# A change to a kernel

A Trainium2 kernel in raw Bass. Each change is traced through the code before it is run; then its result is given, and at the end why.

## The inputs

The reference program's inputs, by name, type and shape:

~~~text
x: float32 [32, 128, 128]
ctx_1024: float32 [32, 128, 128]
g_xattn: float32 [4]
g_ffn: float32 [4]
L0_xattn_Wq: float32 [128, 1024]
L0_xattn_bq: float32 [1024]
L0_xattn_Wk: float32 [128, 1024]
L0_xattn_bk: float32 [1024]
L0_xattn_Wv: float32 [128, 1024]
L0_xattn_bv: float32 [1024]
L0_xattn_Wo: float32 [1024, 128]
L0_xattn_bo: float32 [128]
L0_ffn_gate_w: float32 [8, 128]
L0_ffn_w1: float32 [8, 128, 128]
L0_ffn_b1: float32 [8, 128]
L0_ffn_w2: float32 [8, 128, 128]
L0_ffn_b2: float32 [8, 128]
L0_ffn_w3: float32 [8, 128, 128]
L0_ffn_b3: float32 [8, 128]
L0_ffn_sw1: float32 [256, 128]
L0_ffn_sw2: float32 [256, 128]
L0_ffn_sw3: float32 [128, 256]
L1_xattn_igate_kernel: float32 [384, 4]
L1_xattn_igate_bias: float32 [4]
L1_xattn_fgate_kernel: float32 [384, 4]
L1_xattn_fgate_bias: float32 [4]
L1_xattn_rms_scale: float32 [32]
L1_ffn_gate_w: float32 [8, 128]
L1_ffn_lb_bias: float32 [8]
L1_ffn_expert_gate_w: float32 [8, 64, 128]
L1_ffn_expert_up_w: float32 [8, 64, 128]
L1_ffn_expert_down_w: float32 [8, 128, 64]
L1_ffn_shared_gate_w: float32 [128, 128]
L1_ffn_shared_up_w: float32 [128, 128]
L1_ffn_shared_down_w: float32 [128, 128]
L2_xattn_ln_m_g: float32 [128]
L2_xattn_ln_m_b: float32 [128]
L2_xattn_ln_l_g: float32 [128]
L2_xattn_ln_l_b: float32 [128]
L2_xattn_Wq: float32 [128, 1024]
L2_xattn_Wkv: float32 [128, 2048]
L2_xattn_Wout: float32 [1024, 128]
L2_ffn_router_w: float32 [8, 128]
L2_ffn_router_b: float32 [8]
L2_ffn_fc1_w: float32 [8, 512, 128]
L2_ffn_fc1_b: float32 [8, 512]
L2_ffn_fc2_w: float32 [8, 128, 512]
L2_ffn_fc2_b: float32 [8, 128]
L2_ffn_layer_scale: float32 [8, 128]
L3_xattn_Wq: float32 [128, 128]
L3_xattn_Wk: float32 [128, 128]
L3_ffn_ln1_weight: float32 [128]
L3_ffn_ln1_bias: float32 [128]
L3_ffn_ln2_weight: float32 [128]
L3_ffn_ln2_bias: float32 [128]
L3_ffn_qkv_weight: float32 [192, 128]
L3_ffn_proj_weight: float32 [128, 128]
L3_ffn_router_weight: float32 [128, 8]
L3_ffn_moe_w1: float32 [8, 128, 256]
L3_ffn_moe_w2: float32 [8, 256, 128]
~~~

## The kernel

This version passes the check below. Parts that the changes do not touch are left out, as marked.

~~~python
from contextlib import ExitStack
import numpy as np
import concourse.bass as bass
from concourse import mybir
F32 = mybir.dt.float32
BF16 = mybir.dt.bfloat16
ALU = mybir.AluOpType
ACT = mybir.ActivationFunctionType
AX = mybir.AxisListType
ds = bass.ds
P = 128
NB = 32
# ... lines 13 to 16 left out
BANK = 512
LN_EPS = 1e-5
class Chain:
    def __init__(self, eng, sem, base=0):
        self.eng, self.sem, self.base, self.n = eng, sem, base, 0
# ... lines 22 to 27 left out
def wait_apart(eng, sem):
    eng.sem_inc(sem, 1)
def per_row(ap, n):
    return ap.unsqueeze(2).to_broadcast([ap.shape[0], ap.shape[1], n])
# ... lines 32 to 46 left out
    def sb(self, name, shape, dt=F32):
        return self.ctx.enter_context(self.nc.sbuf_tensor(f"{self.name}_{name}", shape, dt))
    def ps(self, name, shape, dt=F32):
        return self.ctx.enter_context(self.nc.psum_tensor(f"{self.name}_{name}_ps", shape, dt))
    def sem(self, name):
        sem = self.sem_ctx.enter_context(self.nc.semaphore(f"{self.name}_{name}"))
        if self.sem_ctx is not self.ctx:
            self.stage.sems.append(sem)
        return sem
# ... lines 56 to 63 left out
        for sem in last:
# ... lines 65 to 76 left out
    def wait(self, eng):
        eng.wait_ge(self.arrived, 16 * len(self.loads))
class KeysAhead:
# ... lines 80 to 92 left out
    def take(self, act, i):
# ... lines 94 to 97 left out
        act.activation(self.kept[i % n][:, :], self.banks[i % len(self.banks)][:, :], ACT.Copy).then_inc(self.taken, 1)
# ... lines 99 to 254 left out
def normalise(nc, k, name, source="x", twice=False, gain=None, shift=None, gate_w=None, logits=None, arriving=None,
              fetch=(), gains=None, attended=None):
    with ExitStack() as ctx:
# ... lines 258 to 283 left out
        with nc.Block() as block:
# ... lines 285 to 383 left out
            def _(act):
# ... lines 385 to 402 left out
                def take(g):
                    act.wait_ge(turned, g + 1)
                    place = k.cols[:, g * BANK:(g + 1) * BANK]
                    if gain is None:
                        act.activation(place, turned_ps[g % BANKS][:, :], ACT.Copy).then_inc(evacuated, 1)
# ... lines 408 to 441 left out
def normalise_measured(nc, k, name, twice=False, gain=None, shift=None, keep_rows=False, gate_w=None, columns=None,
# ... lines 443 to 447 left out
    with ExitStack() as ctx:
# ... lines 449 to 464 left out
        with nc.Block() as block:
# ... lines 466 to 532 left out
            def _(act):
# ... lines 534 to 543 left out
                def take(g):
# ... lines 545 to 551 left out
                    if gain is None:
                        act.activation(place, turned_cols, ACT.Copy).then_inc(evacuated, 1)
# ... lines 554 to 567 left out
def l0_attention(nc, k):
    H, DK = 16, 64
    C = H * DK // P
    SC = 1.0 / DK ** 0.5
    BODY, LAST_LAG = 2, 2
    LOOPS = (NB - 1 - LAST_LAG) // BODY
    with ExitStack() as ctx:
# ... lines 575 to 580 left out
        v = [s.sb(f"v{i}", [P, H, DK]) for i in two]
        probs = [s.sb(f"probs{i}", [P, H, P]) for i in two]
# ... lines 583 to 585 left out
        nm = s.sb("nm", [P, H])
        sums, inv = ([s.sb(f"{n}{i}", [P, H]) for i in two] for n in ("sums", "inv"))
# ... lines 588 to 591 left out
        (s_mm, v_mm, q_mm, k_mm, av_mm, y_mm, nm_ready, probs_done, v_out, q_ready,
         k_ready, inv_ready, v_ready, o_ready, x_done, bo_added, bq_ready, bo_ready) = (s.sem(n) for n in (
             "s_mm", "v_mm", "q_mm", "k_mm", "av_mm", "y_mm", "nm_ready",
             "probs_done", "v_out", "q_ready", "k_ready", "inv_ready", "v_ready", "o_ready", "x_done", "bo_added",
# ... lines 596 to 599 left out
        def wait(eng, sem, q, per_tile, value):
            n = q * (BODY * per_tile) + value
            if not isinstance(q, int) or n >= 1:
                eng.wait_ge(sem, n)
        def schedule(eng, steps):
            def run(q, c):
                for step, behind in steps:
                    if not isinstance(q, int) or 0 <= q * BODY + c - behind < NB:
                        step(q, c - behind)
            for c in range(-1, LAST_LAG):
                run(0, c)
            with eng.Fori(0, LOOPS) as q:
                for c in range(LAST_LAG, LAST_LAG + BODY):
                    run(q, c)
            for c in range(LAST_LAG, NB + LAST_LAG - LOOPS * BODY):
                run(LOOPS, c)
        def tile(q, c):
            return (q * BODY + c) % NB
        with nc.Block() as block:
            zero_last_stage(block, k)
            @block.sync
            def _(sp):
# ... lines 622 to 625 left out
                schedule(sp, [(load, -1)])
            @block.tensor
            def _(pe):
# ... lines 629 to 649 left out
                def scores(q, c):
                    wait(pe, q_ready, q, 2, 2 * (c + 1))
                    wait(pe, k_ready, q, 2, 2 * (c + 1))
                    wait(pe, probs_done, q, H, H * c)
# ... lines 654 to 660 left out
                def apply(half):
                    def run(q, c):
                        if half == 0:
                            wait(pe, probs_done, q, H, H * (c + 1))
                            wait(pe, v_ready, q, 1, c + 1)
                        if half == 0:
                            wait(pe, x_done, q, 1, c)
                        else:
                            wait(pe, o_ready, q, 2, 2 * c)
# ... lines 670 to 676 left out
                def output(q, c):
                    wait(pe, o_ready, q, 2, 2 * (c + 1))
# ... lines 679 to 682 left out
                schedule(pe, [(scores, 0), (values, 0), (apply(0), 1), (apply(1), 1), (queries, -1), (keys, -1),
                              (output, 1)])
            @block.scalar
            def _(act):
                w.wait(act)
                def exps(half):
# ... lines 689 to 696 left out
                def take_output(half):
                    def run(q, c):
                        wait(act, av_mm, q, 2, 2 * c + half + 1)
                        act.activation(oT[:, 4 * half:4 * half + 4, :],
                                       av_ps[half][:, :].rearrange("p (c n) -> p c n", c=4), ACT.Copy).then_inc(o_ready, 1)
# ... lines 702 to 709 left out
                schedule(act, [(exps(0), 0), (take_output(0), 1), (exps(1), 0), (take_output(1), 1), (take_keys, -1)])
            @block.gpsimd
            def _(pool):
# ... lines 713 to 718 left out
                def scale_values(q, c):
                    wait(pool, v_out, q, 2, 2 * (c + 1))
                    wait(pool, inv_ready, q, 1, c + 1)
                    pool.tensor_tensor(v[c % 2][:, :, :], v[c % 2][:, :, :], per_row(inv[c % 2][:, :], DK), ALU.mult
                                       ).then_inc(v_ready, 1)
                schedule(pool, [(add_bias, 0), (scale_values, 0)])
            @block.vector
            def _(dve):
# ... lines 727 to 745 left out
                def take_queries(q, c):
                    for half in two:
                        wait(dve, q_mm, q, 2, 2 * c + half + 1)
                        dve.scalar_tensor_tensor(out=qT[:, 4 * half:4 * half + 4, :],
                                                 in0=proj[half][:, :].rearrange("p (c n) -> p c n", c=4), scalar=SC,
                                                 in1=per_row(bq_scaled[:, 4 * half:4 * half + 4], P),
                                                 op0=ALU.mult, op1=ALU.add).then_inc(q_ready, 1)
                def invert(q, c):
                    wait(dve, probs_done, q, H, H * (c + 1))
                    wait(dve, v_ready, q, 1, c - 1)
                    dve.reciprocal(inv[c % 2][:, :], sums[c % 2][:, :]).then_inc(inv_ready, 1)
                def add_output(q, c):
# ... lines 758 to 760 left out
                    dve.scalar_tensor_tensor(out=xt, in0=av_ps[0][:, 0:D], scalar=k.tg[:, 0:1], in1=xt,
                                             op0=ALU.mult, op1=ALU.add).then_inc(x_done, 1)
                def measure(q, c):
                    wait(dve, x_done, q, 1, c + 1)
                    dve.bn_stats(k.stats[:, ds(tile(q, c), 1), :].rearrange("p o s -> p (o s)"),
                                 k.x[:, ds(tile(q, c), 1), :].rearrange("p o d -> p (o d)")).then_inc(k.measured, 1)
                schedule(dve, [(maxima(0), 0), (add_output, 2), (take_values(0), 0), (maxima(1), 0), (take_values(1), 0),
                               (take_queries, -1), (invert, 0), (measure, 2)])
def top_two(link, dve, k, p, rest, eq, first, best, sel):
    for i, src in enumerate((p, rest)):
        link(dve.tensor_reduce(best[i][:, :], src[:, :, :], AX.X, ALU.max))
        link(dve.tensor_tensor(eq[:, :, :], src[:, :, :], per_row(best[i][:, :], E), ALU.is_equal))
        link(dve.tensor_tensor(eq[:, :, :], eq[:, :, :], per_group(k.rank[:, :], NB), ALU.mult))
        link(dve.tensor_reduce(first[:, :], eq[:, :, :], AX.X, ALU.max))
        link(dve.tensor_tensor(sel[i][:, :, :], eq[:, :, :], per_row(first[:, :], E), ALU.is_equal))
# ... lines 776 to 778 left out
def l0_mixture(nc, k):
# ... lines 780 to 783 left out
    AHEAD = 4
    with ExitStack() as ctx:
# ... lines 786 to 822 left out
        with nc.Block() as block:
# ... lines 824 to 973 left out
            def _(act):
# ... lines 975 to 977 left out
                def sum_ahead(g):
                    act.wait_ge(x2_mm, g + 1)
                    act.activation(acc[g][:, :], x2_ps[g % 2][:, :], ACT.Copy).then_inc(ahead_summed, 1)
                for g in range(AHEAD):
                    for c in range(SH):
# ... lines 983 to 990 left out
                        act.activation(x3[c][:, :], x3_ps[n % 2][:, :], ACT.Copy).then_inc(x3_kept, 1)
# ... lines 992 to 1018 left out
            def _(dve):
                link = Chain(dve, chain)
                link(dve.tensor_reduce(red[:, :], k.logits[:, :, :], AX.X, ALU.max))
                dve.tensor_tensor(p[:, :, :], k.logits[:, :, :], per_row(red[:, :], E), ALU.subtract).then_inc(shifted, 1)
# ... lines 1023 to 1025 left out
                link(dve.tensor_tensor(p[:, :, :], p[:, :, :], per_row(red[:, :], E), ALU.mult))
# ... lines 1027 to 1090 left out
def l1_gates(nc, k):
    NH = 4
# ... lines 1093 to 1235 left out
def l1_attention(nc, k):
    NH, HD = 4, 32
    SC = HD ** -0.5
    PAIRS = NB // 2
    with ExitStack() as ctx:
# ... lines 1241 to 1250 left out
        den, inv, ss, rs = ([s.sb(f"{n}{i}", [P, 2 * NH]) for i in two] for n in ("den", "inv", "ss", "rs"))
        hid, sq, scaled = ([s.sb(f"{n}{i}", [P, 2 * NH, HD]) for i in two] for n in ("hid", "sq", "scaled"))
        s_ps = s.ps("s", [P, NH, BANK])
        o_ps = [s.ps(f"o{i}", [P, BANK]) for i in two]
# ... lines 1255 to 1261 left out
        (w_in, filled, made, scale_made, v_ready, m_masked, s_mm, av_mm, d_ready, c_ready, den_step, hid_ready, sq_ready,
         summed, var_ready, rs_ready, weighed, scaled_ready, x_done) = (s.sem(n) for n in (
             "w_in", "filled", "made", "scale_made", "v_ready", "m_masked", "s_mm", "av_mm", "d_ready", "c_ready", "den_step",
             "hid_ready", "sq_ready", "summed", "var_ready", "rs_ready", "weighed", "scaled_ready", "x_done"))
# ... lines 1266 to 1276 left out
        with nc.Block() as block:
# ... lines 1278 to 1340 left out
            def _(pe):
# ... lines 1342 to 1350 left out
                def apply(n):
# ... lines 1352 to 1357 left out
                    for h in range(NH):
                        at = (j * NH + h) * (HD + 1)
                        ins = pe.matmul(o_ps[b % 2][:, at:at + HD + 1], c[n % 2][:, h, :], v_all[:, n, h, :],
# ... lines 1361 to 1386 left out
            def _(act):
                def take_ahead(job):
                    act.wait_ge(kv_mm, job + 1)
                    wait_slot(act, job)
                    act.activation(kept[job % SLOTS][:, :], kv_ps[job % 2][:, :], ACT.Copy).then_inc(act_kept, 1)
# ... lines 1392 to 1409 left out
            def _(dve):
# ... lines 1411 to 1423 left out
                def sums(b):
                    o = o_ps[b % 2][:, 0:2 * NH * (HD + 1)].rearrange("p (h d) -> p h d", h=2 * NH)
# ... lines 1426 to 1431 left out
                    dve.reciprocal(inv[i][:, :], den[i][:, :]).then_inc(den_step, 1)
# ... lines 1433 to 1435 left out
                    dve.tensor_tensor(hid[i][:, :, :], o[:, :, 0:HD], per_row(inv[i][:, :], HD), ALU.mult
# ... lines 1437 to 1445 left out
                def add(b):
# ... lines 1447 to 1449 left out
                    dve.tensor_tensor(scaled[i][:, :, :], scaled[i][:, :, :], per_row(rs[i][:, :], HD), ALU.mult
# ... lines 1451 to 1453 left out
                    dve.tensor_tensor(xt, xt, scaled[i][:, :, :], ALU.add).then_inc(x_done, 1)
                def measure(b):
                    dve.wait_ge(x_done, b + 1)
# ... lines 1457 to 1476 left out
def l1_mixture(nc, k):
    PAIRS, NC, RING = E // 2, E // 2 + 1, 4
    FIRST_KEYS, LATER_KEYS = 14, 3
    with ExitStack() as ctx:
# ... lines 1481 to 1511 left out
        with nc.Block() as block:
# ... lines 1513 to 1627 left out
            def _(act):
# ... lines 1629 to 1637 left out
                for g in range(NG):
                    act.wait_ge(mask_turned, g + 1)
                    act.activation(mask_rows[:, g * BANK:(g + 1) * BANK], y_ps[g % 2][0:E, :], ACT.Copy).then_inc(mask_taken, 1)
# ... lines 1641 to 1656 left out
            def _(dve):
# ... lines 1658 to 1668 left out
                link(dve.tensor_tensor(p[:, :, :], p[:, :, :], per_row(red[:, :], E), ALU.mult))
# ... lines 1670 to 1727 left out
def l2_attention(nc, k):
    H, DK, KV = 16, 64, 2 * P
    H8, Q4 = 8, 4
    SC = DK ** -0.5
    ROUNDS = NB * H // H8
    BODY, FIRST, LAST_LAG = 2, 4, 2
    LOOPS = (ROUNDS - 1 - FIRST) // BODY
    TILE = 1 / BODY
    two = range(2)
    with ExitStack() as ctx:
# ... lines 1738 to 1748 left out
        nm, sums, inv = ([[s.sb(f"{n}{i}{a}", [P, 2, 2]) for a in two] for i in two] for n in ("nm", "sums", "inv"))
# ... lines 1750 to 1752 left out
        (k_mm, q_mm, p_mm, v_mm, y_mm, s_mm, av_mm, k_ready, q_ready, p0_ready, p1_ready, v_ready, x_done,
         nm_ready, probs_done, inv_ready, scaled, t_ready, o_ready) = (s.sem(n) for n in (
             "k_mm", "q_mm", "p_mm", "v_mm", "y_mm", "s_mm", "av_mm", "k_ready", "q_ready", "p0_ready", "p1_ready",
             "v_ready", "x_done", "nm_ready", "probs_done", "inv_ready", "scaled", "t_ready", "o_ready"))
        def wait(eng, sem, q, per_round, value, most=None):
            n = q * int(BODY * per_round) + value
            if isinstance(q, int) and most is not None:
                n = min(n, most)
            if not isinstance(q, int) or n >= 1:
                eng.wait_ge(sem, n)
        def schedule(eng, steps):
            def run(q, c):
                for step, behind in steps:
                    if not isinstance(q, int) or 0 <= q * BODY + c - behind < ROUNDS:
                        step(q, c - behind)
            for c in range(-2, FIRST):
                run(0, c)
            with eng.Fori(0, LOOPS) as q:
                for c in range(FIRST, FIRST + BODY):
                    run(q, c)
            for c in range(FIRST, ROUNDS + LAST_LAG - LOOPS * BODY):
                run(LOOPS, c)
# ... lines 1775 to 1782 left out
        with nc.Block() as block:
            zero_last_stage(block, k)
            @block.sync
            def _(sp):
# ... lines 1787 to 1795 left out
                schedule(sp, [(load_keys, -2), (load_values, 0)])
            @block.gpsimd
            def _(pool):
                def scale(q, c, a):
                    wait(pool, inv_ready, q, 2, 2 * c + a + 1)
                    p = probs[c % 2][a]
                    pool.tensor_tensor(p[:, :, :], p[:, :, :],
                                       per_row(inv[c % 2][a][:, :, :].rearrange("p i o -> p (i o)"), KV), ALU.mult
# ... lines 1804 to 1808 left out
                schedule(pool, [(place_tile, 1), (part(scale, 0), 0), (part(scale, 1), 0)])
            @block.tensor
            def _(pe):
# ... lines 1812 to 1825 left out
                def apply(q, c):
# ... lines 1827 to 1830 left out
                    wait(pe, o_ready, q, 1, c)
# ... lines 1832 to 1839 left out
                def keys(q, c, a):
                    if a == 0:
                        wait(pe, x_done, q, 1, c - 3)
# ... lines 1843 to 1856 left out
                def turn_probs(q, c, a):
                    wait(pe, scaled, q, 2, 2 * c + a + 1)
                    for j in two:
                        if a == 1:
                            wait(pe, p1_ready if j else p0_ready, q, 2, 2 * c + 1)
                        elif last(q, c):
                            wait(pe, p1_ready if j else x_done, q, 1 + j, 2 * c if j else c - 1)
# ... lines 1864 to 1883 left out
                def output(q, c):
                    wait(pe, o_ready, q, 1, c + 1)
                    wait(pe, p0_ready, q, 2, 2 * (c + 2), most=2 * ROUNDS)
                    if isinstance(q, int) and q * BODY + c == ROUNDS - 1:
                        wait(pe, x_done, q, 1, c)
# ... lines 1889 to 1892 left out
                schedule(pe, [(scores, 0), (apply, 2), (part(keys, 0), -1), (queries, -1), (part(keys, 1), -1),
# ... lines 1894 to 1896 left out
            def _(act):
                def exps(a, odd):
# ... lines 1899 to 1906 left out
                def take_keys(q, c, a):
                    wait(act, k_mm, q, 2, 2 * c + a + 1)
                    wait(act, s_mm, q, 4, 4 * (c - 2) + 2 * (a + 1))
                    act.activation(kT[c % 2][:, 1, 2 * a:2 * a + 2, :], side[2 * a][:, 0:2 * P].rearrange("p (i s) -> p i s", i=2),
                                   ACT.Copy).then_inc(k_ready, 1)
                def take_p(q, c, a):
                    wait(act, p_mm, q, 4, 4 * c + 2 * a + 1)
                    wait(act, av_mm, q, 1, c)
                    act.activation(pT[a][0][:, :, :], side[0][:, :].rearrange("p (h s) -> p h s", h=Q4), ACT.Copy
                                   ).then_inc(p0_ready, 1)
                def take_output(q, c):
                    wait(act, av_mm, q, 1, c + 1)
                    wait(act, y_mm, q, 1, c)
                    act.activation(oT[:, :, :], av_ps[:, :].rearrange("p (i s) -> p i s", i=4), ACT.Copy
                                   ).then_inc(o_ready, 1)
                schedule(act, [(exps(0, 0), 0), (exps(0, 1), 0), (take_output, 2), (part(take_keys, 0), -1), (exps(1, 0), 0),
                               (part(take_keys, 1), -1), (part(take_p, 0), 1), (exps(1, 1), 0), (part(take_p, 1), 1)])
            @block.vector
            def _(dve):
# ... lines 1926 to 1937 left out
                def take_p(q, c, a):
# ... lines 1939 to 1947 left out
                def invert(q, c, a):
                    wait(dve, probs_done, q, H8, H8 * c + 4 * (a + 1))
                    dve.reciprocal(inv[c % 2][a][:, :, :], sums[c % 2][a][:, :, :]).then_inc(inv_ready, 1)
                def add_output(q, c):
                    wait(dve, y_mm, q, 1, c + 1)
                    wait(dve, x_done, q, 1, c)
                    xt = k.x[:, ds(tile(q, c), 1), :].rearrange("p o d -> p (o d)")
                    dve.scalar_tensor_tensor(out=xt, in0=side[0][:, 0:D], scalar=k.tg[:, 2:3], in1=xt,
                                             op0=ALU.mult, op1=ALU.add).then_inc(x_done, 1)
                def measure(q, c):
                    if c % 2:
                        wait(dve, x_done, q, 1, c + 1)
                        dve.bn_stats(k.stats[:, ds(tile(q, c), 1), :].rearrange("p o s -> p (o s)"),
                                     k.x[:, ds(tile(q, c), 1), :].rearrange("p o d -> p (o d)")).then_inc(k.measured, 1)
                schedule(dve, [(maxima, 0), (take_queries, -1), (part(invert, 0), 0), (part(take_p, 0), 1),
                               (part(take_values, 0), 1), (part(take_p, 1), 1), (part(take_values, 1), 1),
                               (part(invert, 1), 0), (add_output, 2), (measure, 2)])
def last_mixture(nc, k, name, gate, capacity, w):
    with ExitStack() as ctx:
        s = Space(nc, ctx, name, k)
        w1, w2 = w.w1, w.w2
        CH, OB = 2, 4
# ... lines 1970 to 1978 left out
        o_ps = [s.ps(f"o{i}", [P, BANK]) for i in range(OB)]
# ... lines 1980 to 1984 left out
        with nc.Block() as block:
# ... lines 1986 to 2002 left out
            def _(pe):
# ... lines 2004 to 2011 left out
                def output(g, u):
# ... lines 2013 to 2015 left out
                    for j in range(G4):
                        for i in range(CH):
                            ins = pe.matmul(o_ps[u % OB][:, j * D:(j + 1) * D], hidden[u % 2][:, i, j * P:(j + 1) * P],
# ... lines 2019 to 2056 left out
            def _(dve):
                link = Chain(dve, chain)
                link(dve.tensor_reduce(red[:, :], k.logits[:, :, :], AX.X, ALU.max))
                dve.tensor_tensor(p[:, :, :], k.logits[:, :, :], per_row(red[:, :], E), ALU.subtract).then_inc(shifted, 1)
# ... lines 2061 to 2063 left out
                link(dve.tensor_tensor(p[:, :, :], p[:, :, :], per_row(red[:, :], E), ALU.mult))
# ... lines 2065 to 2070 left out
                for i in range(2):
                    link(dve.tensor_tensor(eq[:, :, :] if i else rest[:, :, :], sel[i][:, :, :], per_row(best[i][:, :], E),
# ... lines 2073 to 2092 left out
                def add(g, u):
# ... lines 2094 to 2100 left out
                    for j in range(G4):
                        xt = k.x[:, ds(g * G4 + j, 1), :].rearrange("p o d -> p (o d)")
                        dve.scalar_tensor_tensor(out=xt, in0=o_ps[u % OB][:, j * D:(j + 1) * D],
# ... lines 2104 to 2110 left out
def l3_attention(nc, k):
    H, DA, ROUNDS = 16, 8, 4
    Q4, NQ = 4, 4
    SC = DA ** -0.5
    BODY = 4
    LAST_LAG = 3
    AHEAD = 4
    FIRST = BODY
    LOOPS = (NB - AHEAD - FIRST) // BODY
# ... lines 2120 to 2125 left out
    with ExitStack() as ctx:
# ... lines 2127 to 2132 left out
        WV = 32
        v = [s.sb(f"v{i}", [P, H, WV]) for i in range(4)]
        oT = s.sb("oT", [P, BANK])
        qT, kT = s.sb("qT", [P, P]), [s.sb(f"kT{i}", [P, Q4, P]) for i in two]
        score = [s.sb(f"score{i}", [P, H, P]) for i in range(4)]
        work = s.sb("work", [P, H, P])
        top = [s.sb(f"top{i}", [P, ROUNDS, H, 8]) for i in two]
        nm = [s.sb(f"nm{i}", [P, H]) for i in two]
        probs = [s.sb(f"probs{i}", [P, H, P]) for i in two]
# ... lines 2142 to 2148 stand in the diff
        base = k.l1f_w.w_down[:, 0:GT, :]
        w_stage, w_sum = [s.sb(f"l2w_stage{i}", [P, GT, E]) for i in two], s.sb("l2w_sum", [P, NB])
        wT = s.sb("l2wT", [E, WIDE])
        bias_out = s.sb("l2bias_out", [P, GT, D])
        stats = s.sb("stats", [P, GT, 6])
        dif, both, spread, mean, rstd, shift = (s.sb(n, [P, GT]) for n in (
# ... lines 2155 to 2168 left out
        place = spare(score[2], 0, E, LQ)
        capacity = int(1.2 * (NB * P // E + 1))
        ov_ps, p_ps, o2_ps, misc_ps = (s.ps(n, [P, BANK]) for n in ("o", "p", "l2o", "misc"))
        s_ps = [s.ps(f"s{i}", [P, BANK]) for i in two]
        h_ps = [s.ps(f"l2h{i}", [P, BANK]) for i in two]
# ... lines 2174 to 2180 stand in the diff
             "filled", "v_ready", "q_mm", "q_ready", "s_mm", "s_ready", "found", "nm_ready",
             "probs_done", "compared", "masked", "p_mm", "p_ready", "av_mm", "inv_ready", "o_ready", "x_done"))
        (chain, carry_made, shifted, exped, queue_ready, counted, routed) = (s.sem(n) for n in (
            "chain", "carry_made", "shifted", "exped", "queue_ready", "counted", "routed"))
        (summed, h_mm, act_done, o_mm, y_ready, x_added, w_staged, wT_mm, wT_ready, bias_mm, bias_ready,
         base_step, measured, norm_step, norm_done, turned, cols_ready) = (s.sem(n) for n in (
             "summed", "h_mm", "act_done", "o_mm", "y_ready", "x_added", "w_staged", "wT_mm", "wT_ready",
             "bias_mm", "bias_ready", "base_step", "measured", "norm_step", "norm_done", "turned", "cols_ready"))
        FINDS = (2 * ROUNDS - 1) * H
        BASE_STEPS, NORM_STEPS = 3, 10
        def wait(eng, sem, q, per_element, value):
            n = q * int(BODY * per_element) + value
            if not isinstance(q, int) or n >= 1:
                eng.wait_ge(sem, n)
        def schedule(eng, steps, loops=LOOPS, first=-AHEAD, draining=None):
            def run(q, c):
                drain = draining and isinstance(q, int) and q * BODY + c >= NB
                for step, behind in draining if drain else steps:
                    if not isinstance(q, int) or 0 <= q * BODY + c - behind < NB:
                        step(q, c - behind)
            for c in range(first, FIRST):
                run(0, c)
            if loops:
                with eng.Fori(0, loops) as q:
                    for c in range(FIRST, FIRST + BODY):
                        run(q, c)
            for c in range(FIRST, NB + LAST_LAG - loops * BODY):
                run(loops, c)
# ... lines 2209 to 2226 left out
        def for_part(step, n):
            return lambda q, c: step(q, c, n)
        with nc.Block() as block:
            zero_last_stage(block, k)
            @block.sync
            def _(sp):
# ... lines 2233 to 2240 left out
                schedule(sp, [(load, -2)])
# ... lines 2242 to 2244 left out
            def _(pool):
# ... lines 2246 to 2248 left out
                for t in v:
                    pool.memset(t[:, :, :], 0.0).then_inc(v_blank, 1)
                for i, t in enumerate(v):
                    pool.wait_ge(v_blank, i + 1)
                    pool.memset(t[:, :, DA:DA + 1], 1.0).then_inc(filled, 1)
                pool.wait_ge(filled, 4)
                def negate_max(q, c, half):
                    hs = slice(H // 2 * half, H // 2 * (half + 1))
                    wait(pool, found, q, FINDS, FINDS * c + FINDS // 2 * (half + 1))
                    wait(pool, probs_done, q, H, H * (c - 1))
                    pool.tensor_scalar(nm[c % 2][:, hs], top[c % 2][:, 0, hs, 0:1].rearrange("p h o -> p (h o)"), -1.0,
                                       None, ALU.mult).then_inc(nm_ready, 1)
                def take_v(q, c):
                    wait(pool, v_loaded[c % 2], q, 8, 16 * (c // 2 + 1))
                    wait(pool, av_mm, q, NQ, NQ * (c - 3))
                    pool.tensor_scalar(v[c % 4][:, :, 0:DA], v_raw[c % 2][:, :].rearrange("p (h d) -> p h d", h=H),
                                       k.tg[:, 3:4], None, ALU.mult).then_inc(v_ready, 1)
                def mask(q, c, half):
                    for n in range(NQ // 2 * half, NQ // 2 * (half + 1)):
# ... lines 2268 to 2271 left out
                            h = Q4 * n + i
                            ins = pool.tensor_scalar(above[:, i, :], score[c % 4][:, h, :],
                                                     top[c % 2][:, ROUNDS - 1, h, 7:8], None, ALU.is_ge)
                        ins.then_inc(compared, 1)
                        wait(pool, compared, q, NQ, NQ * c + n + 1)
                        wait(pool, probs_done, q, H, H * c + Q4 * n + Q4)
# ... lines 2278 to 2284 stand in the diff
                def stage_weights(q, g):
                    wait(pool, y_ready, q, PARTS, GT * PARTS * (g - 1))
                    wait(pool, wT_mm, q, GROUP, g - 1)
                    if g == 0:
                        pool.wait_ge(routed, 1)
# ... lines 2290 to 2341 left out
                schedule(pool, [(for_part(negate_max, 0), 1), (for_part(negate_max, 1), 1), (in_group(norm_scale, 1), 2 - AHEAD),
                                (take_v, -1), (for_part(mask, 0), 1), (for_part(mask, 1), 1),
                                (add_experts, 1 - AHEAD), (in_group(add_base, 1), -AHEAD),
                                (in_group(stage_weights, 0), -AHEAD), (add_attention, 3)], loops=0,
                         draining=[(add_attention, 3), (for_part(negate_max, 0), 1), (for_part(mask, 0), 1),
                                   (first_powers, 2)])
            @block.tensor
            def _(pe):
# ... lines 2350 to 2368 left out
                    wait(pe, p_ready, q, NQ, NQ * c + n)
                    for i in range(Q4):
                        ins = pe.transpose(p_ps[:, i * P:(i + 1) * P], probs[c % 2][:, Q4 * n + i, :], k.ident[:, :])
                    ins.then_inc(p_mm, 1)
                def apply(q, c, n):
                    wait(pe, p_ready, q, NQ, NQ * c + n + 1)
# ... lines 2375 to 2380 stand in the diff
                                        start=True, stop=True)
                    ins.then_inc(av_mm, 1)
                def turn_out(q, c):
                    wait(pe, o_taken, q, 1, c + 1)
                    for n in range(NQ):
                        ins = pe.transpose(ov_ps[:, n * P:(n + 1) * P], oT[:, n * P:(n + 1) * P], k.ident[:, :])
                    ins.then_inc(o_turned, 1)
# ... lines 2388 to 2473 left out
                schedule(pe, [(for_part(output, 0), 1 - AHEAD), (for_part(hide, 0), -AHEAD), (for_part(hide, 1), -AHEAD),
                              (for_part(output, 1), 1 - AHEAD), (for_part(turn_probs, 0), 2),
                              (in_group(turn_rows, 1), 2 - AHEAD),
                              (for_part(hide, 2), -AHEAD), (for_part(hide, 3), -AHEAD), (for_part(apply, 0), 2),
                              (for_part(turn_probs, 1), 2), (queries, -1), (for_part(hide, 4), -AHEAD),
                              (for_part(hide, 5), -AHEAD), (for_part(apply, 1), 2), (for_part(turn_probs, 2), 2),
                              (for_part(scores, 0), -1), (for_part(hide, 6), -AHEAD), (for_part(hide, 7), -AHEAD),
                              (in_group(bias_rows, 1), -AHEAD),
                              (for_part(apply, 2), 2), (for_part(turn_probs, 3), 2), (in_group(turn_weights, 0), -AHEAD),
                              (for_part(apply, 3), 2), (for_part(scores, 2), -1), (turn_out, 2)], first=0)
            @block.scalar
            def _(act):
# ... lines 2486 to 2489 left out
                def take_cols(q, g):
                    wait(act, turned, q, GROUP, g + 1)
                    act.activation(k.cols[:, ds(first_tile(q, g) * P, WIDE)], misc_ps[:, 0:WIDE], ACT.Copy).then_inc(cols_ready, 1)
                def take_p(q, c, n):
                    wait(act, p_mm, q, NQ, NQ * c + n + 1)
                    wait(act, av_mm, q, NQ, NQ * c + n - 1)
                    act.activation(pT[n % 2][:, :, :], p_ps[:, :].rearrange("p (h s) -> p h s", h=Q4), ACT.Copy
                                   ).then_inc(p_ready, 1)
                def take_o(q, c):
# ... lines 2499 to 2504 stand in the diff
                    if u % GT == 0:
                        wait(act, w_staged, q, GROUP, u // GT + 1)
                    for n in range(2 * GT):
                        e = expert(u, 2 * x + n // GT)
                        ins = act.activation(y[x][:, n, :], output_bank(u, x)[:, n * D:(n + 1) * D], ACT.Copy,
                                             scale=w_stage[u // GT % 2][:, n % GT, e:e + 1])
                    ins.then_inc(y_ready, 1)
                def exps(q, c, n):
# ... lines 2513 to 2519 left out
                def take_queries(q, c):
                    wait(act, q_mm, q, 1, c + 1)
                    wait(act, s_mm, q, NQ, NQ * c)
                    act.activation(qT[:, :], q_ps, ACT.Copy).then_inc(q_ready, 1)
                def take_scores(q, c, n):
                    wait(act, compared, q, NQ, NQ * (c - 3))
                    for i in two:
                        wait(act, s_mm, q, NQ, NQ * c + n + i + 1)
                        act.activation(score[c % 4][:, Q4 * (n + i):Q4 * (n + i) + Q4, :],
                                       s_ps[i][:, :].rearrange("p (r s) -> p r s", r=Q4), ACT.Copy, scale=SC
# ... lines 2530 to 2542 left out
                def take_weights(q, g):
                    wait(act, wT_mm, q, GROUP, g + 1)
                    wait(act, bias_mm, q, GROUP, g)
                    act.activation(wT[:, :], misc_ps[0:E, 0:WIDE], ACT.Copy).then_inc(wT_ready, 1)
                def take_bias(q, g):
                    wait(act, bias_mm, q, GROUP, g + 1)
                    wait(act, base_step, q, BASE_STEPS * GROUP, BASE_STEPS * g)
                    act.activation(bias_out[:, :, :], misc_ps[:, 0:WIDE].rearrange("p (t d) -> p t d", t=GT), ACT.Copy
# ... lines 2551 to 2564 left out
                take_y(0, 0, 0)
                gelus(1, 6, 8)
                take_weights(0, 0)
                take_y(0, 0, 1)
                take_y(0, 1, 0)
                take_bias(0, 0)
                gelus(2, 0, 1)
                take_y(0, 1, 1)
# ... lines 2573 to 2578 left out
                gelus(2, 6, 7)
                take_scores(0, 0, 0)
                gelus(2, 7, 8)
                take_y(0, 2, 0)
                take_scores(0, 0, 2)
                gelus(3, 0, 2)
# ... lines 2585 to 2591 stand in the diff
                               (in_group(take_cols, 1), 2 - AHEAD),
                               (for_part(gelu, 2), -AHEAD), (for_part(gelu, 3), -AHEAD), (for_part(take_p, 1), 2),
                               (take_queries, -1), (for_part(gelu, 4), -AHEAD), (for_part(gelu, 5), -AHEAD),
# ... lines 2595 to 2601 stand in the diff
            def _(dve):
                w.wait(dve)
                wf.wait(dve)
                link = Chain(dve, chain)
                link(dve.tensor_tensor(k.logits[:, :, :], k.logits[:, :, :], per_group(router_bias, NB), ALU.add))
                link(dve.tensor_reduce(red, k.logits[:, :, :], AX.X, ALU.max))
                dve.tensor_tensor(p, k.logits[:, :, :], per_row(red, E), ALU.subtract).then_inc(shifted, 1)
# ... lines 2609 to 2611 left out
                link(dve.tensor_tensor(p, p, per_row(red, E), ALU.mult))
# ... lines 2613 to 2624 left out
                for i in two:
                    dve.tensor_tensor(queued[:, i, :, :], sel[i], per_row(chosen[:, i, :], E), ALU.mult).then_inc(queue_ready, 1)
# ... lines 2627 to 2641 left out
                for i in two:
                    dve.tensor_tensor(sel[i], sel[i], per_row(best[i], E), ALU.mult).then_inc(chain, 1)
# ... lines 2644 to 2649 left out
                def cutoffs(q, c, half):
                    t = top[c % 2]
                    n = FINDS // 2 * half
                    first = H // 2 * half
# ... lines 2654 to 2657 left out
                    for step in range(2 * ROUNDS - 1):
                        for h in range(first, first + H // 2):
# ... lines 2660 to 2666 left out
                            ins.then_inc(found, 1)
                            n += 1
                        if (half, step) == (1, 2) and c == NB - 1:
                            divide(q, c - 2)
                def divide(q, c):
# ... lines 2672 to 2680 stand in the diff
                    for j in range(GT):
                        xt = k.x[:, ds(first_tile(q, g) + j, 1), :].rearrange("p o d -> p (o d)")
                        dve.bn_stats(stats[:, j, :], xt).then_inc(measured, 1)
                def negate_last(q, c):
                    hs = slice(H // 2, H)
# ... lines 2686 to 2692 left out
                def mask_last(q, c):
# ... lines 2694 to 2696 left out
                    for h in range(H // 2, H):
                        dve.wait_ge(probs_done, H * c + h + 1)
# ... lines 2699 to 2703 left out
                def measure_rows(q, c):
                    early = 12
                    tiles = range(early, NB - 1) if c == NB - 1 else range(early)
                    for t in tiles:
                        dve.wait_ge(x_done, t + 1)
# ... lines 2709 to 2712 left out
                schedule(dve, [(divide, 3), (for_part(cutoffs, 0), 0), (for_part(cutoffs, 1), 0),
                               (in_group(measure, 1), 1 - AHEAD)], loops=0,
                         draining=[(divide_last, 3), (negate_last, 1), (mask_last, 2), (measure_rows, 2)])
def l3_block_attention(nc, k):
    H, GK, R, HD, S, PJ = 16, 4, 4, 8, NB, 4
# ... lines 2718 to 2720 left out
    with ExitStack() as ctx:
# ... lines 2722 to 2728 left out
        WV = R * HD + R
# ... lines 2730 to 2733 left out
        score = [s.sb(f"score{i}", [P, H, S]) for i in two]
        mx = [s.sb(f"mx{i}", [P, H]) for i in two]
        inv = s.sb("inv", [P, GK, R])
        pT = s.sb("pT", [P, GK, P])
        ao, aoT = s.sb("ao", [P, H, HD]), s.sb("aoT", [P, P])
# ... lines 2739 to 2743 left out
        o_ps = out_ps[:, 0:GK * WV].rearrange("p (g w) -> p g w", g=GK)
# ... lines 2745 to 2749 left out
        (filled, made, staged, k_mm, v_mm, q_ready, k_ready, v_ready, s_mm, s_out, maxed, shifted, exped,
         inv_ready, p_mm, p_ready, o_mm, ao_ready, aoT_mm, aoT_ready, y_mm, y_ready) = (s.sem(n) for n in (
             "filled", "made", "staged", "k_mm", "v_mm", "q_ready", "k_ready", "v_ready", "s_mm",
             "s_out", "maxed", "shifted", "exped", "inv_ready", "p_mm", "p_ready", "o_mm", "ao_ready",
             "aoT_mm", "aoT_ready", "y_mm", "y_ready"))
        NN = P // PJ
        def wait(eng, sem, q, per_n, value):
            n = q * (BODY * per_n) + value
            if not isinstance(q, int) or n >= 1:
                eng.wait_ge(sem, n)
        def schedule(eng, steps, between=None):
            for c in range(-2, BODY):
                for step, behind in steps:
                    if c - behind >= 0:
                        step(0, c - behind)
            with eng.Fori(0, NN // BODY - 1) as q:
                for c in range(BODY, 2 * BODY):
                    for step, behind in steps:
                        step(q, c - behind)
            if between is not None:
                between()
            for c in range(BODY, 2 * BODY):
                for step, behind in steps:
                    if c - behind < BODY:
                        step(NN // BODY - 1, c - behind)
        def first_position(q, c):
            return ((q * BODY + c) % NN) * PJ
        with nc.Block() as block:
            zero_last_stage(block, k)
            @block.sync
            def _(sp):
# ... lines 2781 to 2805 left out
                schedule(sp, [(store, 3)], take_most)
                sp.wait_ge(att_in, 32 + 16 * PJ * TAIL)
            @block.gpsimd
            def _(pool):
# ... lines 2810 to 2821 left out
                for j in range(PJ):
                    pool.wait_ge(made, 3 + j)
                    part = causal[S * j:S * j + S, :, :].rearrange("p g (r t) -> p (g r) t", r=R)
                    pool.affine_select(out=part, in_=part, compare_op=ALU.is_ge, fill=-3e38,
                                       base=0, pattern=[[0, H], [-1, S]], channel_multiplier=1).then_inc(made, 1)
# ... lines 2827 to 2830 left out
                def gather(q, c):
# ... lines 2832 to 2835 left out
                    wait_apart(pool, k.waited_pool)
                    pool.tensor_copy(stage4[c % 2][:, :, :, :],
                                     stage[c % 2][:, :, :].unsqueeze(2).to_broadcast([P, PJ, R, S])).then_inc(staged, 1)
                def shift(q, c):
                    t = score[c % 2]
                    wait(pool, maxed, q, 1, c + 1)
                    pool.tensor_tensor(t[:, :, :], t[:, :, :], per_row(mx[c % 2][:, :], S), ALU.subtract
# ... lines 2843 to 2849 left out
                schedule(pool, [(gather, -2), (join, 3), (shift, 0)])
            @block.tensor
            def _(pe):
# ... lines 2853 to 2886 left out
                def apply(q, c):
# ... lines 2888 to 2890 left out
                    for j in range(PJ):
                        for g in range(GK):
                            ins = pe.matmul(o_ps[S * j:S * j + S, g, :], pT[:, g, S * j:S * j + S], v[c % 4][:, j, g, :],
# ... lines 2894 to 2904 left out
                schedule(pe, [(scores, 0), (project, -1), (turn_out, 2), (turn_probs, 1), (values, -1), (output, 2), (apply, 1)])
            @block.scalar
            def _(act):
                def exps(q, c):
                    wait(act, shifted, q, 1, c + 1)
                    act.activation(score[c % 2][:, :, :], score[c % 2][:, :, :], ACT.Exp).then_inc(exped, 1)
                def take_p(q, c):
                    wait(act, p_mm, q, 1, c + 1)
                    wait(act, o_mm, q, 1, c)
                    act.activation(pT[:, :, :], p_ps[:, :].rearrange("p (g s) -> p g s", g=GK), ACT.Copy
                                   ).then_inc(p_ready, 1)
                def take_turned(q, c):
                    wait(act, aoT_mm, q, 1, c + 1)
                    wait(act, y_mm, q, 1, c)
                    act.activation(aoT[:, :], aoT_ps, ACT.Copy).then_inc(aoT_ready, 1)
                def take_out(q, c):
                    wait(act, y_mm, q, 1, c + 1)
                    wait(act, y_stored[c % 4], q, 4, 16 * (c // 4))
                    act.activation(y[c % 4][:, 0:D], y_ps, ACT.Copy).then_inc(y_ready, 1)
                def take_q(q, c):
                    wait(act, k_mm, q, 1, c + 1)
                    wait(act, s_mm, q, 1, c - 1)
                    act.activation(qT[c % 2][:, :], q_ps, ACT.Copy).then_inc(q_ready, 1)
                schedule(act, [(take_q, -1), (take_turned, 2), (take_p, 1), (take_out, 2), (exps, 0)])
            @block.vector
            def _(dve):
                dve.wait_ge(made, 3 + PJ + 4)
                w.wait(dve)
                def take_k(q, c):
                    wait(dve, q_ready, q, 1, c + 1)
                    wait(dve, s_mm, q, 1, c - 1)
                    dve.tensor_tensor(kT[c % 2][:, :, :], per_group(k_ps, R), per_row(head_of[:, :], P), ALU.mult
# ... lines 2937 to 2951 left out
                def divide(q, c):
                    wait(dve, o_mm, q, 1, c + 1)
                    dve.reciprocal(inv[:, :, :], o_ps[:, :, R * HD:WV]).then_inc(inv_ready, 1)
                    wait(dve, inv_ready, q, 1, c + 1)
                    wait(dve, aoT_mm, q, 1, c)
                    dve.tensor_tensor(ao[:, :, :].rearrange("p (g r) d -> p g r d", g=GK),
                                      o_ps[:, :, 0:R * HD].rearrange("p g (r d) -> p g r d", r=R),
                                      inv[:, :, :].unsqueeze(3).to_broadcast([P, GK, R, HD]), ALU.mult).then_inc(ao_ready, 1)
# ... lines 2960 to 2962 left out
                schedule(dve, [(soften, 0), (take_k, -1), (take_v, -1), (measure, 3), (divide, 1)])
def program(nc, d, out, first=0, last=99):
    with ExitStack() as ctx:
# ... lines 2966 to 2988 left out
        k.waited_pe, k.waited_pool, k.waited_dve = (s.sem(f"waited_{n}") for n in ("pe", "pool", "dve"))
# ... lines 2990 to 3051 left out
        both = np.concatenate([a.pop(f"L1_ffn_expert_{n}_w").reshape(4, 128, 128),
                               a.pop(f"L1_ffn_shared_{n}_w")[None]])
# ... lines 3054 to 3095 left out
~~~

## The check

Each version is built for the chip and then run in the instruction-level simulator with its race detector on. The run must end, and the outputs must be finite and agree with the reference within bounds. A version can fail by a data race, a semaphore race, a deadlock, NaN or inf, wrong values, a read of memory that it has not written, or a refusal by the build. The simulator fills memory that was never written with NaN and refuses most reads of bytes that still belong to an earlier tile.

## Change 1, to the kernel above

~~~diff
--- before.py
+++ after.py
@@ -2142,7 +2142,7 @@
         above = s.sb("above", [P, Q4, P])
         pT = [s.sb(f"pT{i}", [P, Q4, P]) for i in two]
         inv = s.sb("inv", [P, H])
-        o_norm = s.sb("o_norm", [P, H, DA])
+        o_raw, o_norm = s.sb("o_raw", [P, H, DA]), s.sb("o_norm", [P, H, DA])
         hidden = [k.arena2[:, i * CHUNKS * WIDE:(i + 1) * CHUNKS * WIDE].rearrange("p (c n) -> p c n", c=CHUNKS)
                   for i in range(EX)]
         y = [k.l1f_w.w_gate[:, 0:G4, :], k.l1f_w.w_up[:, 0:G4, :]]
@@ -2174,7 +2174,7 @@
         q_ps = s_ps[1][:, 0:P]
         prefix_ps, total_ps, early_ps = p_ps, ov_ps, s_ps[1]
         o_ps = ov_ps[:, :].rearrange("p (h d) -> p h d", h=H)
-        v_blank, o_taken, o_turned = s.sem("v_blank"), s.sem("o_taken"), s.sem("o_turned")
+        v_blank, o_taken, o_turned, o_read = s.sem("v_blank"), s.sem("o_taken"), s.sem("o_turned"), s.sem("o_read")
         k_loaded, v_loaded = ([s.sem(f"{n}_loaded{i}") for i in two] for n in "kv")
         (filled, v_ready, q_mm, q_ready, s_mm, s_ready, found, nm_ready, probs_done, compared,
          masked, p_mm, p_ready, av_mm, inv_ready, o_ready, x_done) = (s.sem(n) for n in (
@@ -2278,7 +2278,13 @@
                         pool.tensor_tensor(probs[c % 2][:, hs, :], probs[c % 2][:, hs, :], above[:, :, :], ALU.mult
                                            ).then_inc(masked, 1)
                 def add_attention(q, c):
+                    wait(pool, inv_ready, q, 1, c + 1)
                     wait(pool, o_ready, q, 1, c + 1)
+                    wait(pool, x_done, q, 1, c)
+                    wait_apart(pool, k.waited_pool)
+                    pool.tensor_tensor(o_norm[:, :, :], o_raw[:, :, :], per_row(inv[:, :], DA), ALU.mult
+                                       ).then_inc(o_read, 1)
+                    wait(pool, o_read, q, 1, c + 1)
                     xt = k.x[:, ds(tile(q, c), 1), :].rearrange("p o d -> p (o d)")
                     pool.tensor_tensor(xt, xt, o_norm[:, :, :].rearrange("p h d -> p (h d)"), ALU.add
                                        ).then_inc(x_done, 1)
@@ -2375,6 +2381,7 @@
                     if n == 0:
                         wait(pe, v_ready, q, 1, c + 1)
                         wait(pe, o_ready, q, 1, c)
+                        wait(pe, inv_ready, q, 1, c)
                     for i in range(Q4):
                         h = Q4 * n + i
                         ins = pe.matmul(ov_ps[WV * i:WV * i + WV, n * P:(n + 1) * P], v[c % 4][:, h, :], pT[n % 2][:, i, :],
@@ -2499,6 +2506,10 @@
                     wait(act, av_mm, q, NQ, NQ * (c + 1))
                     wait(act, o_turned, q, 1, c)
                     act.activation(oT[:, :], ov_ps[:, :], ACT.Copy).then_inc(o_taken, 1)
+                def take_out(q, c):
+                    wait(act, o_turned, q, 1, c + 1)
+                    wait(act, o_read, q, 1, c)
+                    act.activation(o_raw[:, :, :], o_ps[:, :, 0:DA], ACT.Copy).then_inc(o_ready, 1)
                 def take_y(q, u, x):
                     wait(act, o_mm, q, PARTS, PARTS * u + x + 1)
                     wait(act, x_added, q, ADDS, ADDS * (u - 1) + 2 * (x + 1))
@@ -2585,7 +2596,7 @@
                 take_y(0, 2, 1)
                 gelus(3, 2, 8)
                 take_bias(0, 1)
-                schedule(act, [(for_part(exps, 0), 1), (for_part(exps, 1), 1), (for_part(take_y, 0), 1 - AHEAD),
+                schedule(act, [(take_out, 3), (for_part(exps, 0), 1), (for_part(exps, 1), 1), (for_part(take_y, 0), 1 - AHEAD),
                                (for_part(exps, 2), 1), (for_part(exps, 3), 1),
                                (in_group(norm_rows, 1), 2 - AHEAD), (for_part(gelu, 0), -AHEAD), (for_part(gelu, 1), -AHEAD),
                                (for_part(take_p, 0), 2), (for_part(take_y, 1), 1 - AHEAD),
@@ -2595,7 +2606,7 @@
                                (for_part(take_p, 2), 2), (for_part(take_scores, 0), -1), (for_part(gelu, 6), -AHEAD),
                                (for_part(gelu, 7), -AHEAD), (in_group(take_bias, 1), -AHEAD),
                                (for_part(take_p, 3), 2), (in_group(take_weights, 0), -AHEAD), (take_o, 2), (for_part(take_scores, 2), -1)], first=0,
-                         draining=[(for_part(take_p, 0), 2), (for_part(exps, 0), 1), (for_part(exps, 1), 1), (for_part(take_p, 1), 2),
+                         draining=[(take_out, 3), (for_part(take_p, 0), 2), (for_part(exps, 0), 1), (for_part(exps, 1), 1), (for_part(take_p, 1), 2),
                                    (for_part(take_p, 2), 2), (for_part(take_p, 3), 2), (take_o, 2), (for_part(exps, 2), 1),
                                    (for_part(exps, 3), 1)])
             @block.vector
@@ -2672,9 +2683,6 @@
                     wait(dve, o_turned, q, 1, c + 1)
                     wait(dve, x_done, q, 1, c)
                     dve.reciprocal(inv[:, :], o_ps[:, :, DA:DA + 1].rearrange("p h o -> p (h o)")).then_inc(inv_ready, 1)
-                    wait(dve, inv_ready, q, 1, c + 1)
-                    dve.tensor_tensor(o_norm[:, :, :], o_ps[:, :, 0:DA], per_row(inv[:, :], DA), ALU.mult
-                                      ).then_inc(o_ready, 1)
                 def measure(q, g):
                     wait(dve, x_added, q, ADDS, ADDS * GT * (g + 1))
                     wait(dve, norm_step, q, NORM_STEPS * GROUP, NORM_STEPS * g)
~~~

### Trace

1. The hunks, in order.
- 2142: adds SBUF tile `o_raw` [P, 16, 8] F32, 512 bytes per partition.
- 2174: adds semaphore `o_read`.
- 2278: Pool's `add_attention` gains waits on `inv_ready` and `x_done`, a `wait_apart`, a multiply `o_raw * inv -> o_norm`, and a wait on `o_read`.
- 2375: PE's `apply`, n == 0, also waits on `inv_ready` before writing `ov_ps`.
- 2499: new ACT step `take_out` copies `o_ps[:, :, 0:DA]` to `o_raw` and increments `o_ready`.
- 2585 and 2595: `take_out` leads ACT's steps at lag 3, in the steady and draining lists.
- 2672: DVE's `divide` loses its wait on `inv_ready` and the multiply that incremented `o_ready`. The reciprocal stays.

2. Operand legality. `o_ps` is a view of PSUM `ov_ps`. `take_out` reads PSUM on ScalarE and writes F32 to SBUF, which is allowed. Pool's multiply takes `o_raw`, `inv` and `o_norm`, all SBUF, so the rule that GpSimd has no PSUM port is kept. Shapes: `o_raw` is [128,16,8]; `per_row(inv, 8)` is [128,16,8]; they agree. `o_ps` is [128,16,32] cut to 0:8, which matches `o_raw`. The space growth is 512 bytes and the total cannot be formed.

3. Is each new read written first? `o_raw` is written by `take_out(c)`, whose increment makes `o_ready` c+1, and Pool waits for `o_ready` c+1. `inv` is written by `divide(c)`, and Pool waits for `inv_ready` c+1. `o_norm` is read by the add after `o_read` c+1, incremented by the multiply itself; this also covers Pool's cross-core warning. All three are closed.

4. Are the buffers overwritten too early?
- `o_raw`: `take_out(1)` waits `o_read` >= 1, so the multiply of 0 has read it.
- `inv`: `divide(1)` waits `x_done` >= 1. `x_done` 1 comes from the add of element 0, which follows the wait on that element's `o_read`, so `inv` has been read.
- `o_norm`: the multiply of 1 waits `x_done` >= 1, so the add of 0 has finished.
- `ov_ps`: `apply(1, 0)` waits `o_ready` >= 1 and `inv_ready` >= 1, so both readers of element 0 have completed before PE writes. Without the added wait the reciprocal would be uncovered; with it, this pair closes.

5. Counts through the loop. ACT starts with `first=0`, and round 3 gives `take_out(0)`: `o_turned` >= 1, `o_read` >= 0 (skipped). The dynamic loop runs 6 trips of 4 rounds, 4 to 27. At q = 2, c = 5, round 13, the step receives c = 2, so the element is 10. The waits are 2*4 + 3 = 11 on `o_turned` and 2*4 + 2 = 10 on `o_read`. These are right. The last round, 34, drains element 31: `o_turned` >= 32, `o_read` >= 31. ACT increments `o_ready` 32 times in all, matching the last `add_attention` wait of 32. Each of `o_ready` and `o_read` has a single incrementing step.

6. Can the new order deadlock? In round 10, ACT begins with `take_out(7)`, waiting `o_turned` 8 and `o_read` 7. `turn_out(7)` is the end of PE's round 9; its `take_o(7)` stands in ACT's round 9. `o_read` 7 comes from `add_attention(6)`, the end of Pool's round 9. That needs `take_out(6)`, first in ACT's round 9, and `divide(6)`, first in DVE's round 9. The printed dependences point to earlier work. PE's `apply(8, 0)` in round 10 needs `take_out(7)` and `divide(7)`, both first in their round.

7. The tail. DVE calls `divide(q, c - 2)` inside `cutoffs` for c = 31, so element 29 is inverted there. It needs `o_turned` 30 and `x_done` 29. Those come from PE's round 31 and from `add_attention(28)` in Pool's round 31, neither of which is printed as needing the rest of `cutoffs(31)`. ACT's round 32 opens with `take_out(29)` and Pool's with `add_attention(29)`; both can proceed after `divide(29)`. The body of `divide_last` is left out, so the last two elements' call to `divide` cannot be read. No cycle appears in printed lines.

8. Do the two readers of `ov_ps` meet? Before the change only DVE read the turned output: the reciprocal, then the multiply, on one queue. Now there are two:
- DVE: `dve.reciprocal(inv[:, :], o_ps[:, :, DA:DA + 1]...)`, after `o_turned` c+1 and `x_done` c.
- ACT: `act.activation(o_raw[:, :, :], o_ps[:, :, 0:DA], ACT.Copy)`, after `o_turned` c+1 and `o_read` c.

`ov_ps` is [P, BANK] F32, 512 * 4 = 2048 bytes, exactly one bank. Both operands cover all 128 partitions, so they share the bank in all four quadrants. The columns differ (0:8 against 8 of each 32). "PSUM — Partial Sum Buffer" in the Trainium skill says disjoint columns do not help, and that a ScalarE read beside a VectorE read of one bank × quadrant raises `PSUM_COLLISION`, mostly with wrong data.

9. Does any wait order that pair? For element 0, both become eligible at `o_turned` = 1; the other waits are at 0. DVE's chain has no wait on `o_ready`, and ACT's `take_out` has none on `inv_ready`. For element 10 the extra waits are `x_done` 10 and `o_read` 10, both concerning Pool's work on element 9. They order element 10 after element 9, not the two reads of element 10 between themselves. PE's and Pool's joins on both semaphores come after both reads. The pair stays unordered for all 32 elements.

10. Could they be kept apart by timing? DVE may be late with `cutoffs`, but that is no ordering. Elsewhere, in `l3_block_attention`, `take_k` on DVE waits `q_ready` from ACT's `take_q`, an ordering of the two engines' evacuations; no such edge exists here. Whether the detector reports a bank conflict between two reads is the remaining uncertainty, as their bytes are disjoint.

11. Weighing. The data flow, counts and buffer reuse close, and no deadlock shows. The one fault is the bank shared by `take_out(c)` on ACT and `divide(c)` on DVE, present from element 0 with no edge in either direction. The forecast is a PSUM bank conflict, reported as a data race.

Verdict before the run: it fails with a data race (chance of passing: 24 in 100).

### Result

The version failed with a data race.

~~~text
PsumBankConflict: PSUM bank conflict (core 0): Activation READ(l3a_o_ps) and the earlier DVE READ(l3a_o_ps) both use PSUM bank 0, partitions 0-31, and nothing orders them: the earlier instruction is DVE instruction #2433 and engine Activation is only synchronized with DVE instructions through #2318.
Prior Instruction I-16778 : DVE Reciprocal wait:S[l3a_o_turned]>=1 out=[dt.float32@l3a_inv_set:[[16, 128], [1, 16]]] in=[dt.float32@l3a_o_ps_set+8:[[512, 128], [32, 16]]]  update:S[l3a_inv_ready]++1
Current Instruction I-15246 : ACT Activation wait:S[l3a_o_turned]>=1 out=[dt.float32@l3a_o_raw_set:[[128, 128], [1, 128]]] in=[dt.float32@l3a_o_ps_set:[[512, 128], [32, 16], [1, 8]], 0, 1, 0] func=ActivationFunctionType.Copy  update:S[l3a_o_ready]++1
  Fi
~~~

## Trying a fix

Steps 8 and 9 found it: DVE #2433 is the `Reciprocal`, ACT's is the copy into `o_raw`, and both wait only for `l3a_o_turned` >= 1. ACT knows DVE through #2318. The cut message ends at "Fi". `take_out` must wait for `inv_ready`, incremented by that read.

~~~diff
--- before.py
+++ after.py
@@ -2509,4 +2509,5 @@
                 def take_out(q, c):
                     wait(act, o_turned, q, 1, c + 1)
+                    wait(act, inv_ready, q, 1, c + 1)
                     wait(act, o_read, q, 1, c)
                     act.activation(o_raw[:, :, :], o_ps[:, :, 0:DA], ACT.Copy).then_inc(o_ready, 1)
~~~

The reciprocal of element c now completes before ACT reads the bank, and `apply` of c+1 waits for `o_ready`, so the next reciprocal follows ACT's read. `inv_ready` reaches c+1 once per element, and no space is added. The new risk is a cycle in the tail: ACT's round 32 waits for the `divide` of 29 inside `cutoffs`, and the last two elements likely come from `divide_last`. Printed dependences point backwards, so passing is likely. Chance of passing: 85 in 100.

The patched version passed the check.

The pass confirms that waiting for `inv_ready` in `take_out` cures the conflict and closes no cycle in the simulator; the patched version was not run on a chip. It gives up any overlap of ACT's copy with the reciprocal and keeps the rest of the change. The waits for `inv_ready` in `apply` and `add_attention` are now implied by `o_ready`. That `divide_last` handles the last two elements was a guess at left-out lines.

## Why change 1 failed

The Trainium skill's "PSUM — Partial Sum Buffer" forbids two engines in one bank and 32-partition quadrant at once, even for two reads of disjoint columns. Before the change both reads of the turned output stood in `divide`, on DVE's one queue. The page measured a ScalarE read beside a VectorE read raising `PSUM_COLLISION`, mostly with wrong data, when the streams overlap; whether these overlap on a chip was not run.

The trace in hindsight. Steps 8 and 9 decided it, and they hold. The counts of step 5 hold when recounted: 6 trips cover rounds 4 to 27, round 13 gives element 10 with waits 11 and 10, and round 34 gives element 31. The result settles step 10's doubt: the detector does report two reads of disjoint bytes in one bank. Step 7 left the body of `divide_last` open because it is not printed, and the failure on element 0 does not depend on it. The patched version adds an edge from `divide` to `take_out` and still passes, which supports the finding of no deadlock in step 6.

To carry over. When part of a PSUM evacuation moves from one engine to another, look for a chain of waits, direct or through other engines, that orders each pair of accesses by the two engines to the same bank and quadrant, one way or the other. A shared producer semaphore and a later consumer that joins on both do not order the two reads of one element.
